# A change to a kernel

A Trainium2 kernel in Tile. Each change is traced through the code before it is run; then its result is given, and at the end why.

## The inputs

From the reference program:

~~~python
kernel_name = 'mk_cond_seq_d2_seqx_r4_4821d2'
~~~

The reference program's inputs, by name, type and shape:

~~~text
x: float32 [8, 512, 256]
cond_256: float32 [8, 64]
L0_cond_norm_w: float32 [256, 64]
L0_cond_up_w: float32 [2048, 256]
L0_cond_down_w: float32 [256, 1024]
L1_cond_attn_gamma_w: float32 [256, 64]
L1_cond_attn_beta_w: float32 [256, 64]
L1_cond_W_q: float32 [256, 256]
L1_cond_W_k: float32 [256, 256]
L1_cond_W_v: float32 [256, 256]
L1_cond_W_o: float32 [256, 256]
L1_cond_attn_alpha_w: float32 [256, 64]
L1_cond_ffn_gamma_w: float32 [256, 64]
L1_cond_ffn_beta_w: float32 [256, 64]
L1_cond_gate_w: float32 [1024, 256]
L1_cond_hidden_w: float32 [1024, 256]
L1_cond_out_w: float32 [256, 1024]
L1_cond_out_b: float32 [256]
L1_cond_ffn_alpha_w: float32 [256, 64]
~~~

## The kernel

This version passes the check below. Parts that the changes do not touch are left out, as marked.

~~~python
import heapq
import math
from contextlib import ExitStack
import concourse.bass as bass
import concourse.tile as tile
from concourse import mybir
from concourse._compat import with_exitstack
from concourse.masks import make_identity
F32 = mybir.dt.float32
BF16 = mybir.dt.bfloat16
F32R = mybir.dt.float32r
# ... lines 12 to 17 stand in the diff
P = 128
B, S, D, C = 8, 512, 256, 64
FF = 1024
NT = S // P
NC = D // P
NF = FF // P
DH = 16
H = D // DH
EPS = 1e-6
MAGIC = 12582912.0
class Val:
    __slots__ = ("pool", "slot", "writers", "readers", "touch", "left", "end")
    def __init__(self, pool=None):
        self.pool, self.slot = pool, None
        self.writers, self.readers = [], []
# ... lines 33 to 39 stand in the diff
    PATIENCE = 1.0
# ... lines 41 to 48 stand in the diff
        for v in reads:
            deps.update(v.writers)
            v.readers.append(o.n)
        for v in writes:
            deps.update(v.writers)
            deps.update(v.readers)
            v.writers, v.readers = [o.n], []
        deps.discard(o.n)
        o.deps = deps
        o.vals = list(dict.fromkeys([*writes, *reads, *also]))
        for v in o.vals:
            v.touch += 1
        o.users, o.waiting, o.ready, o.end = [], len(deps), 0.0, None
        for d in deps:
            self.ops[d].users.append(o.n)
        self.ops.append(o)
        return o
    def order(self):
        never = float("inf")
        until = {}
        free = {e: 0.0 for e in ("PE", "ACT", "DVE", "POOL", "SP")}
        cand = {e: [] for e in free}
        mode, run = "full", 0.0
        marks = {None}
        out, events = [], [0.0]
        for o in self.ops:
            for v in o.vals:
                v.left = v.touch
            if not o.waiting:
                cand[o.engine].append(o)
        queue = {p: [] for p in self.pools if p != "fill"}
        seen = set()
        for o in sorted(self.ops, key=lambda o: (o.at, o.n)):
            for v in o.vals:
                if v.pool in queue and v not in seen:
                    seen.add(v)
                    queue[v.pool].append(v)
        def place(o):
            got, taken, when = [], set(), 0.0
            for v in o.vals:
                if v.pool is None or v.slot is not None:
                    continue
                if v.pool in queue and v not in queue[v.pool][: len(self.pools[v.pool])]:
                    return never, None
                best, slot = never, None
                for s in self.pools[v.pool]:
                    if taken.isdisjoint(s):
                        t = max(until.get(x, 0.0) for x in s)
                        if t < best:
                            best, slot = t, s
                if slot is None:
                    return never, None
                when = max(when, best)
                got.append((v, slot))
                taken.update(slot)
            return when, got
        while events:
# ... lines 106 to 109 left out
            while again:
                again = False
                for e in free:
# ... lines 113 to 115 left out
                    late = e == "PE" and run > self.RUN
                    for o in sorted(cand[e], key=lambda o: (late and o.gate is not None, o.at, o.n)):
# ... lines 118 to 121 left out
                        if when <= now + 1e-9:
                            if soon and o.mode != mode and soon[1].mode != o.mode:
                                ways = self.SWITCH[o.mode] + (soon[1].mode == mode) * self.SWITCH[mode]
# ... lines 125 to 128 left out
                        if when < never:
                            heapq.heappush(events, when)
                            if e == "PE" and soon is None and when <= now + 1.0:
                                soon = when, o
                    if pick is None:
                        continue
# ... lines 135 to 142 left out
                    marks.add(o.mark)
                    o.end = now + o.cost
                    if e == "PE":
                        if o.mode != mode:
                            o.end += self.SWITCH[o.mode]
                            mode = o.mode
                        run = 0.0 if mode == "rows" else run + o.cost * (o.gate is not None)
                    free[e] = o.end
                    heapq.heappush(events, o.end)
                    out.append(o)
                    again = True
                    for v in o.vals:
                        v.left -= 1
                        v.end = max(v.end, o.end)
                        if v.left == 0 and v.slot is not None:
                            for x in v.slot:
                                until[x] = v.end
# ... lines 160 to 166 stand in the diff
        assert len(out) == len(self.ops), "the plan is stuck"
        return out
def mm(n, k=1):
    return k * (4 * n / 2.4 + 6) / 1e3
def act(n):
    return (n / 1.2 + 125) / 1e3
def dve(n):
    return (n / 0.96 + 115) / 1e3
def pool(n):
    return (2.3 * n + 100) / 1e3
# ... lines 177 to 179 left out
def two_layers(ctx: ExitStack, tc: tile.TileContext, x, cond_t, cond_w, up_t, down_t, qkvo_t, gh_t, out_t, out_b, out):
    nc = tc.nc
    ve, se, pe, gp, sp = nc.vector, nc.scalar, nc.tensor, nc.gpsimd, nc.sync
    const = ctx.enter_context(tc.tile_pool(name="const", bufs=1))
    stat = ctx.enter_context(tc.tile_pool(name="stat", bufs=4))
    dram = ctx.enter_context(tc.tile_pool(name="dram", bufs=1, space=DRAM))
    banks_pool = ctx.enter_context(tc.tile_pool(name="banks", bufs=1, space=PSUM))
    banks = banks_pool.tile([P, 8, S], F32, name="banks")
    a4 = const.tile([P, 12, 2 * S], F32, name="a4")
    a2 = const.tile([P, 20, S], F32, name="a2")
    aq = const.tile([P, 12, S], F32R, name="aq")
# ... lines 191 to 196 stand in the diff
        "hl0": [("4", 10)],
        "htp": [("4", 8)],
        "xn": [("4", 5)],
        "ht": [("4", 6), ("4", 7)],
        "es": [("4", i) for i in (0, 1, 2, 3)],
        "zn": [("4", 8), ("4", 9)],
        "hl": [("4", i) for i in (4, 10, 11)],
        "htw": [("4", 9)],
        "wup": [("2", i) for i in range(8)],
# ... lines 206 to 209 left out
        "gt": [("2", i) for i in range(10)],
        "t": [("2", 10), ("2", 11)],
        "hid": [("2", 12), ("2", 13)],
        "w": [("2", 14), ("2", 15), ("2", 16)],
        "zc": [("2", 17), ("2", 18)],
        "s": [("2", 19)],
        "al": [("al", 0), ("al", 1)],
# ... lines 217 to 224 stand in the diff
    plan = Plan(pools)
    def mem(v):
        kind, i = v.slot[0]
        arena = {"b": banks, "4": a4, "2": a2, "q": aq, "al": als, "ob": obs}[kind]
        n = len(v.slot)
        return arena[:, i, :] if n == 1 else arena[:, i : i + n, :]
    ct = const.tile([C, B], F32, name="ct")
    magic = const.tile([P, 1], F32, name="magic")
    qkvo = const.tile([P, NC, 4, D], F32, name="qkvo")
    gh = const.tile([P, NC, 2, FF], F32, name="gh")
    wout = const.tile([P, NF, D], F32, name="wout")
    ob = const.tile([P, D], F32, name="ob")
    als = const.tile([P, 2, 2 * D], F32, name="als")
    obs = const.tile([P, 2, D], F32, name="obs")
    ald = dram.tile([B, 2 * D], F32, name="ald")
    x1 = const.tile([P, B, NT, D], F32, name="x1")
    vts = const.tile([P, 2, NT, H, 32], F32, name="vts")
    hld = dram.tile([2, NC, 2, 8, 4, DH, S], F32, name="hld")
    zd = dram.tile([2, NC, 2, P, S], F32, name="zd")
    rd = dram.tile([2, NC, 8, S], F32, name="rd")
    tops = const.tile([P, 2, 4, NT], F32, name="tops")
    rest = const.tile([P, 2, 4, NT], F32, name="rest")
    thirds = const.tile([P, 2, NT, P], BF16, name="thirds")
    shifts = const.tile([P, 2, S], BF16, name="shifts")
    pick = const.tile([P, 2, P], BF16, name="pick")
    cvec = const.tile([P, 5, NC, B], F32, name="cvec")
    ident = const.tile([P, P], F32, name="ident")
    ones = const.tile([P, P], F32, name="ones")
    part = const.tile([P, NF], F32, name="part")
    mean = const.tile([P, 1], F32, name="mean")
    rec = const.tile([P, NC, S // DH], F32, name="rec")
    power = const.tile([P, NT], F32, name="power")
    inv = const.tile([P, 1], F32, name="inv")
    sums = const.tile([P, B, NT], F32, name="sums")
    rstds = const.tile([P, B, NT], F32, name="rstds")
    V = {n: Val() for n in ("ct", "qkvo", "gh", "wout", "ob", "ald", "cvec", "const", "part", "mean", "inv", "gelu", "scale")}
# ... lines 261 to 263 left out
    vx1 = [[Val() for _ in range(NT)] for _ in range(B)]
    vvt = [Val(), Val()]
    vrec = [Val(), Val()]
    vrd = [Val(), Val()]
    vtop = [Val(), Val()]
    vthird = [Val(), Val()]
    vshift = [Val(), Val()]
    vhld = [[[[Val() for _ in range(4)] for _ in range(2)] for _ in range(NC)] for _ in range(2)]
    vzd = [[Val() for _ in range(NC)] for _ in range(2)]
    op = plan.op
# ... lines 274 to 279 stand in the diff
    def load(name, dst, src, at, cost=0.6, gate=None):
        op("SP", cost, lambda: sp.dma_start(out=dst(), in_=src), writes=[V[name]], at=at, gate=gate)
    load_x(0, -90)
    load("ct", lambda: ct, cond_t, -89)
    load("nw", lambda: mem(V["nw"])[:C, :D], cond_w[:, :D], -88)
    wup, up_v = {}, up_t.rearrange("(c p) f -> p c f", p=P)
    def load_up(c, k):
        v = wup[c, k] = Val("wup")
        op("SP", dma(256), lambda: sp.dma_start(out=mem(v), in_=up_v[:, c, k * 512 : (k + 1) * 512]), writes=[v], at=-80)
    for k in (2, 0, 3, 1):
        for c in range(NC):
            load_up(c, k)
    load(
        "wd",
        lambda: mem(V["wd"]).rearrange("p a (f d) -> p (a f) d", d=D),
# ... lines 295 to 298 left out
    load("cw", lambda: mem(V["cw"]).rearrange("p a b -> p (a b)")[:C, : 7 * D], cond_w, -50, dma(450))
    for c in range(NC):
        load("qkvo", lambda c=c: qkvo[:, c], qkvo_t[c * P : (c + 1) * P].rearrange("p (s d) -> p s d", s=4),
             50 + 5 * c, dma(512), ("up", 1, c))
    for c in range(NC):
        for s in range(2):
            load("gh", lambda c=c, s=s: gh[:, c, s], gh_t[c * P : (c + 1) * P, s * FF : (s + 1) * FF],
                 80 + 20 * c + 5 * s, dma(512), ("up", 2 + c, s))
    for k in range(2):
        load("wout", lambda k=k: wout[:, 4 * k : 4 * k + 4],
             out_t[4 * k * P : (4 * k + 4) * P].rearrange("(c p) d -> p c d", p=P), 160 + 5 * k, dma(512), ("up", 4, k))
    load("ob", lambda: ob, out_b.partition_broadcast(P), 170, gate=("up", 4, 2))
    row = const.tile([P, 1], I32, name="row")
    pair = const.tile([P, 1], F32, name="pair")
    def constants():
        make_identity(nc, ident)
        gp.memset(ones, 1.0)
        gp.memset(power, -0.5)
        gp.memset(magic, -MAGIC)
        gp.iota(row, pattern=[[0, 1]], base=0, channel_multiplier=1)
    def constants2():
        ve.tensor_scalar(row, row, 60, None, op0=ALU.bitwise_and)
# ... lines 321 to 365 left out
        reads=[V["wd"]], writes=[V["part"]], at=9,
# ... lines 367 to 369 left out
        reads=[V["part"], V["const"]], writes=[pmean], at=9,
# ... lines 371 to 373 left out
        "DVE", 1.2, lambda: ve.tensor_scalar(wd_flat(), wd_flat(), inv, MAGIC, op0=ALU.mult, op1=ALU.add),
        reads=[V["inv"]], writes=[V["wd"]], at=9,
    )
    op(
        "DVE", 1.2, lambda: ve.tensor_scalar(wd_flat(), wd_flat(), MAGIC, -1.0, op0=ALU.subtract, op1=ALU.max),
        writes=[V["wd"]], at=9,
    )
    for k in range(2):
        op(
            "DVE", 0.7,
            lambda k=k: ve.tensor_scalar(
# ... lines 385 to 388 left out
    def norm(src, vsrc, scale, bias, name, at, step, pool="ht", gated=False):
        vs = Val()
        ssq = [None]
        def squares():
            ssq[0] = stat.tile([P, NT], F32, tag="ssq", name=f"ssq_{name}")
        junk, vjunk = Val("xn"), None
        xn = junk
        for t in range(NT):
            def square(t=t):
                if t == 0:
                    squares()
                ve.scalar_tensor_tensor(
                    mem(xn)[:, t * D : (t + 1) * D], in0=src()[:, t, :], scalar=1.0, in1=src()[:, t, :],
                    op0=ALU.mult, op1=ALU.mult, accum_out=ssq[0][:, t : t + 1],
                )
            op("DVE", 0.43, square, reads=[vsrc[t]], writes=[vs, xn], at=at)
        rstd = [None]
        def root():
            ms = stat.tile([P, NT], F32, tag="ms", name=f"ms_{name}")
            gp.tensor_scalar(ms, ssq[0], 1.0 / D, EPS, op0=ALU.mult, op1=ALU.add)
            rstd[0] = stat.tile([P, NT], F32, tag="rstd", name=f"rstd_{name}")
            gp.tensor_tensor(rstd[0], ms, power, op=ALU.pow)
        op("POOL", 1.2, root, writes=[vs], at=at)
        for t in range(NT):
            op(
                "DVE", 0.35,
                lambda t=t: ve.tensor_scalar(
                    mem(xn)[:, t * D : (t + 1) * D], src()[:, t, :], rstd[0][:, t : t + 1], None, op0=ALU.mult
                ),
# ... lines 418 to 423 stand in the diff
                for t in range(NT):
                    pe.transpose(
                        mem(pt)[:, t * P : (t + 1) * P], mem(xn)[:, t * D + c * P : t * D + (c + 1) * P], ident
# ... lines 427 to 433 stand in the diff
                lambda c=c, pt=pt: se.activation(
                    mem(ht)[:, c * S : (c + 1) * S], mem(pt), AF.Identity, bias=bias(c), scale=scale(c)
                ),
                reads=[pt, V["cvec"]], writes=[ht], at=at + (2 + c) * step,
            )
        return ht
    LATE = 2
    L0 = 35.0
    T0 = L0 * (B - LATE)
# ... lines 443 to 447 left out
    def fill(s):
        return T0 + STEP * (s + 0.55)
    def after(place):
        s = math.floor((place - T0) / STEP - 0.55 + 1e-6)
        return min(s, 16 * B - 1) if s >= 0 else None
    vrstd = [Val() for _ in range(B)]
    def norm0(b):
        at, step = (-20.0, 0.1) if b == 0 else (L0 * b - 26, 4)
        junk = Val("xn")
        def square(t):
            se.activation(
                mem(junk)[:, t * D : (t + 1) * D], x1[:, b, t, :], AF.Square, accum_out=sums[:, b, t : t + 1]
            )
        for t in range(NT):
            op("ACT", 0.45, lambda t=t: square(t), reads=[vx1[b][t]], writes=[junk, vrstd[b]], at=at + 2)
        def root():
            gp.tensor_scalar(sums[:, b], sums[:, b], 1.0 / D, EPS, op0=ALU.mult, op1=ALU.add)
            gp.tensor_tensor(rstds[:, b], sums[:, b], power, op=ALU.pow)
        op("POOL", 1.2, root, writes=[vrstd[b]], at=at + 2)
        ht = Val("htw" if b == B - 1 else "ht")
        for c in range(NC):
            pt = Val("fill")
            def transposes(c=c, pt=pt):
                for t in range(NT):
                    pe.transpose(mem(pt)[:, t * P : (t + 1) * P], x1[:, b, t, c * P : (c + 1) * P], ident)
            op("PE", 0.5, transposes, reads=[*vx1[b], V["const"]], writes=[pt], at=at + (2 + c) * step, also=[ht])
            op(
                "ACT", 0.65,
                lambda c=c, pt=pt: se.activation(
                    mem(ht)[:, c * S : (c + 1) * S], mem(pt), AF.Identity, scale=cvec[:, 0, c, b : b + 1]
                ),
                reads=[pt, V["scale"]], writes=[ht], at=at + (2 + c) * step,
            )
        return ht
    def up_tile(b, t, ht, at, late=False):
        h = Val("hw" if late else "h")
        gs = [Val("g"), Val("g")]
        us = {}
# ... lines 486 to 492 stand in the diff
        def gelu(*js):
# ... lines 494 to 527 stand in the diff
        def top():
            st["top"] = stat.tile([P, 1], F32, tag="top", name=f"top_{b}_{t}")
            ve.tensor_reduce(st["top"], mem(h), AX.X, ALU.max, apply_absolute_value=True)
        def scales():
            st["t127"] = stat.tile([P, 1], F32, tag="t127", name=f"t127_{b}_{t}")
            ve.tensor_scalar(st["t127"], st["top"], 1e-5, 1.0 / 127.0, op0=ALU.max, op1=ALU.mult)
            st["sc"] = stat.tile([P, 1], F32, tag="sc", name=f"sc_{b}_{t}")
            ve.reciprocal(st["sc"], st["t127"])
            st["back"] = stat.tile([P, 1], F32, tag="back", name=f"back_{b}_{t}")
            ve.tensor_scalar(st["back"], st["t127"], mean, None, op0=ALU.mult)
        op("DVE", 1.2, top, reads=[h], writes=[vst], at=a8)
        op("DVE", 0.6, scales, reads=[V["mean"]], writes=[vst], at=a8)
        op(
            "DVE", 0.7, lambda: ve.tensor_scalar(mem(h), mem(h), st["sc"], MAGIC, op0=ALU.mult, op1=ALU.add),
# ... lines 542 to 544 left out
        op(
            "ACT", act(1024), lambda: se.activation(mem(q).bitcast(BF16), mem(h), AF.Identity, bias=magic),
            reads=[h], writes=[q], at=a8,
        )
        op(
            "DVE", 0.35,
            lambda: ve.tensor_scalar(
# ... lines 552 to 555 left out
        qt, py = Val("qt"), Val("fill")
        def qtrans():
            sp.dma_start_transpose(
                mem(qt).bitcast(BF16).rearrange("p (f t) -> p f t", f=NF), mem(q).bitcast(BF16)
            )
        def down():
            i = mem(qt).bitcast(BF16)
            for f in range(NF):
                w = mem(wq[f // 4]).bitcast(BF16)[:, (f % 4) * D : (f % 4 + 1) * D]
                (quarters if late else pe.matmul)(
                    mem(py)[:, :D], i[:, f * P : (f + 1) * P], w, start=f == 0, stop=f == NF - 1
                )
        op("SP", 1.5, qtrans, reads=[q], writes=[qt], at=a8)
        op("PE", 0.9, down, reads=[qt, *wq], writes=[py], at=a14, gate=after(a14) if late else None,
           mode="columns" if late else "full")
        op(
            "DVE", 0.42,
            lambda: ve.scalar_tensor_tensor(
                x1[:, b, t, :], in0=mem(py)[:, :D], scalar=st["back"], in1=x1[:, b, t, :],
                op0=ALU.mult, op1=ALU.add,
            ),
            reads=[py, vst], writes=[vx1[b][t]], at=a14,
        )
    hts = {0: norm0(0)}
    for b in range(B - LATE):
        load_x(b + 2, L0 * b + 1, ("up", b, 0))
        hts[b + 1] = norm0(b + 1)
        for t in range(NT):
            up_tile(b, t, hts[b], L0 * b + L0 / 4 * t)
    units = [(b, c, j) for b in range(B) for c in range(NC) for j in range(2)]
    val, shifted = {}, {}
    def project(b, at, places):
        ht = norm(
# ... lines 589 to 607 stand in the diff
                    ve.tensor_tensor(mem(hl)[:, S:].bitcast(F32R), mem(pp), mem(hl)[:, :S], op=ALU.subtract)
                def send(l, k, hl=hl, c=c, s=s):
                    sp.dma_start(out=hld[b % 2, c, s, :, k], in_=mem(hl)[:, l * S : (l + 1) * S])
                op("ACT", act(512), high, reads=[pp], writes=[hl], at=a)
                op("DVE", dve(512), low, reads=[pp], writes=[hl], at=a)
# ... lines 613 to 641 stand in the diff
        for s in range(2):
            def fetch(s=s):
                sp.dma_start(
                    out=mem(w)[:, 2 * s : 2 * s + 2, :].bitcast(F32),
                    in_=hld[b % 2, c, s, 4 * j : 4 * j + 4].rearrange("(p e) k d s -> (e k d) p s", e=2),
                )
            op("SP", dma(512), fetch, reads=vhld[b % 2][c][s], writes=[w], at=at)
    def tile_of(m, s, p, e):
        return mem(val["qk", m])[64 * e : 64 * e + 64, 2 * s + p, :]
    def half_step(s, p):
        now = s if 0 <= s < 4 * len(units) else None
        then = s + LEAD if s + LEAD < 4 * len(units) else None
        at = when(s + HALF * p)
        if now is not None:
            n, kc = divmod(now, 4)
            sc = Val("sc")
            def scores():
                for e in range(2):
                    r = slice(64 * e, 64 * e + 64)
                    pe.matmul(mem(sc)[:, e, :], pick[r, p, :], shifts[r, n % 2, :], start=True, stop=False)
                for e in range(2):
                    pe.matmul(
                        mem(sc)[:, e, :], tile_of(n, 1, p, e)[:, kc * P : (kc + 1) * P], tile_of(n, 0, p, e),
                        start=False, stop=True,
                    )
            op(
                "PE", 0.43, scores, reads=[val["qk", n], vshift[n % 2], V["const"]], writes=[sc], at=at, mode="rows",
                mark=None if p else s,
            )
        if then is not None:
            m, qc = divmod(then, 4)
            pm = Val("pm")
            def maxima():
                for e in range(2):
                    pe.matmul(
                        mem(pm)[:, e, :], tile_of(m, 0, p, e)[:, qc * P : (qc + 1) * P], tile_of(m, 1, p, e),
# ... lines 678 to 695 left out
        at = when(4 * m - LEAD + 3 + HALF)
# ... lines 697 to 727 left out
    def gather(n):
        b, c, j = units[n]
        pa, zc = val["pa", n], Val("zc")
        at = when(4 * n + 5.1)
# ... lines 732 to 738 left out
        zn, s = val["zn", b], Val("s")
        def z_of():
            return mem(zn)[:, c * S : (c + 1) * S]
# ... lines 742 to 744 left out
        op(
            "SP", 0.6,
            lambda: sp.dma_start(out=r, in_=blocks()[:, DH, :].rearrange("h (k s) -> h k s", k=DH)),
            reads=[d], writes=[vr], at=at,
        )
        op("SP", dma(256), lambda: sp.dma_start(out=z_of(), in_=blocks()[:, :DH, :]), reads=[d], writes=[zn], at=at)
        op("DVE", 0.35, lambda: ve.reciprocal(r, r), writes=[vr], at=at)
        op(
            "SP", 0.6, lambda: sp.dma_start(out=rd[b % 2, c].rearrange("h (k s) -> h k s", k=DH), in_=r),
            reads=[vr], writes=[vrd[c]], at=at,
        )
        op(
            "SP", dma(256),
            lambda: sp.dma_start(out=mem(s), in_=rd[b % 2, c].unsqueeze(1).to_broadcast([8, DH, S])),
            reads=[vrd[c]], writes=[s], at=at,
        )
        op(
            "POOL", pool(512), lambda: gp.tensor_tensor(z_of(), z_of(), mem(s), op=ALU.mult),
            reads=[s], writes=[zn], at=at + 2,
        )
    def load_gates(b):
        v = val["al", b] = Val("al")
        op(
            "SP", 0.6, lambda: sp.dma_start(out=mem(v), in_=ald[b].partition_broadcast(P)),
            reads=[V["ald"]], writes=[v], at=when(16 * b + 8), gate=16 * b + 4,
        )
        o = val["ob", b] = Val("ob")
        op(
            "POOL", 0.7, lambda: gp.tensor_tensor(mem(o), ob, mem(v)[:, D:], op=ALU.mult),
            reads=[v, V["ob"]], writes=[o], at=when(16 * b + 9),
# ... lines 775 to 805 stand in the diff
            lambda: x1[:, b], vx1[b], lambda c: cvec[:, 3, c, b : b + 1], lambda c: cvec[:, 4, c, b : b + 1],
            f"c{b}", at, 0.5, gated=b < B - 1,
        )
        al, o = val["al", b], val["ob", b]
        for u in range(NT // 2):
            xs = x1[:, b, 2 * u : 2 * u + 2, :]
            op(
                "POOL", pool(512),
                lambda xs=xs: gp.tensor_tensor(xs, xs, mem(o).unsqueeze(1).to_broadcast([P, 2, D]), op=ALU.add),
                reads=[o], writes=vx1[b][2 * u : 2 * u + 2], at=at + 5,
# ... lines 816 to 837 stand in the diff
                reads=[ps[0], V["gelu"]], writes=[t], at=a,
            )
            op(
                "DVE", dve(512) + 0.05,
                lambda t=t, i=ps[0]: ve.scalar_tensor_tensor(
                    mem(t), in0=mem(t), scalar=1.0, in1=mem(i), op0=ALU.add, op1=ALU.mult
                ),
                reads=[ps[0]], writes=[t], at=a,
            )
            op(
                "ACT", act(512), lambda h=hid, i=ps[1]: se.activation(mem(h), mem(i), AF.Identity, scale=0.5),
                reads=[ps[1]], writes=[hid], at=a,
            )
            op(
                "POOL", pool(512), lambda t=t, h=hid, g=gt: gp.tensor_tensor(mem(g), mem(t), mem(h), op=ALU.mult),
                reads=[t, hid], writes=[gt], at=a,
# ... lines 854 to 883 stand in the diff
        load_unit(m, T0 - 60 + 2 * m)
    hts[B - 1] = norm0(B - 1)
    for s in range(-LEAD, 4 * len(units)):
        w, k = divmod(s, 16)
        m, qc = divmod(s + LEAD + 4, 4)
        if qc == 0 and 2 <= m < len(units):
# ... lines 890 to 898 left out
        if w >= 0 and k == 0 and w + 1 < B:
            project(w + 1, fill(s - 1), [fill(s + d) for d in (1, 3, 6, 9, 11, 13)])
        if s == 0:
            for n in range(LATE * NT):
                b, t = B - LATE + n // NT, n % NT
                up_tile(b, t, hts[b], lambda i, n=n: fill((0.5 + 2.05 * n if n < LATE * NT - 1 else 17.5) + i), True)
        if w >= 0 and k == 8:
            load_gates(w)
        if w >= 1 and k == 0:
            d = s + 2.5 + 0.8 * (w - 1)
            project_out(w - 1, fill(d))
            swiglu(w - 1, fill(d), d + 2.5, fill, PACE)
    weigh(4 * len(units) - 1)
    gather(len(units) - 1)
    project_out(B - 1, when(16 * B))
    swiglu(B - 1, when(16 * B), 16 * B + 9, when)
    with tc.manual_schedule():
        for o in plan.order():
            o.fn()
# ... lines 918 to 921 left out
):
# ... lines 923 to 942 left out
    args = [
        nc.dram_tensor(f"in_{name}_dram", a.shape, mybir.dt.from_np(a.dtype), kind="ExternalInput").ap()
        for name, a in arrays.items()
    ]
    args.append(nc.dram_tensor("out_0_dram", (B, S, D), F32, kind="ExternalOutput").ap())
# ... lines 948 to 951 left out
~~~

## The check

Each version is built for the chip and then run in the instruction-level simulator with its race detector on. The run must end, and the outputs must be finite and agree with the reference within bounds. A version can fail by a data race, a semaphore race, a deadlock, NaN or inf, wrong values, a read of memory that it has not written, or a refusal by the build. The simulator fills memory that was never written with NaN and refuses most reads of bytes that still belong to an earlier tile. Tile gives a tile its slot at its first write; tiles of one tag take their slots in the order in which the code first writes them, while other ready work may be reordered; a deadlock over slots is found when the kernel is built. The race detector takes semaphore waits and drains, with what follows from them, as order. Queue order serves between TensorE's matmuls and transposes, except in the row-tile case below; on another engine it does not order a compute instruction's write after an earlier compute instruction's read, whatever the distance. It also counts as data races, when nothing orders them, two engines on one PSUM bank and 32-partition quadrant, reads included; two matmuls from different row tiles of one tiling mode into one bank and quadrant; and two Pool instructions in which different Q7 cores both read or both write the same 16 partitions, the cores being counted from each operand's start partition. A wait on an engine's compute instruction covers its earlier compute instructions. Most reads of SBUF or PSUM bytes last written under another tensor's name are refused, padding included.

## Change 1, to the kernel above

~~~diff
--- before.py
+++ after.py
@@ -12,6 +12,7 @@
 I32 = mybir.dt.int32
 AF = mybir.ActivationFunctionType
 ALU = mybir.AluOpType
+SYNC = mybir.DependencyInfo(mybir.DependencyClass.Sync, mybir.DependencyReason.DATA)
 AX = mybir.AxisListType
 PSUM = bass.MemoryType.PSUM
 DRAM = bass.MemoryType.DRAM
@@ -33,7 +34,7 @@
         self.touch, self.left, self.end = 0, 0, 0.0
 class Op:
     __slots__ = ("engine", "cost", "fn", "deps", "vals", "at", "n", "users", "waiting", "ready", "end", "mode",
-                 "gate", "mark")
+                 "gate", "mark", "synced")
 class Plan:
     LATENCY = {"PE": 0.25, "ACT": 0.12, "DVE": 0.10, "POOL": 0.15, "SP": 2.5}
     SWITCH = {"full": 0.2, "rows": 0.12, "columns": 0.12}
@@ -41,8 +42,9 @@
     RUN = 4.5
     def __init__(self, pools):
         self.pools, self.ops = pools, []
-    def op(self, engine, cost, fn, reads=(), writes=(), at=0.0, also=(), mode="full", gate=None, mark=None):
+    def op(self, engine, cost, fn, reads=(), writes=(), at=0.0, also=(), mode="full", gate=None, mark=None, synced=False):
         o = Op()
+        o.synced = synced
         o.gate, o.mark = gate, mark
         o.engine, o.cost, o.fn, o.at, o.n, o.mode = engine, cost, fn, at, len(self.ops), mode
         deps = set()
@@ -160,7 +162,7 @@
                     for u in o.users:
                         w = self.ops[u]
                         w.waiting -= 1
-                        late = self.LATENCY[e] * (w.engine != e or e in ("SP", "DVE"))
+                        late = self.LATENCY[e] * (w.engine != e or e in ("SP", "DVE") or w.synced)
                         w.ready = max(w.ready, o.end + late)
                         if not w.waiting:
                             cand[w.engine].append(w)
@@ -191,6 +193,7 @@
     pools = {
         "u": [("b", i) for i in range(4)],
         "fill": [("b", i) for i in (7, 5, 6)],
+        "two": [("b", i) for i in (7, 6, 5, 3, 2)],
         "acc": [("b", 4)],
         "h": [("4", i) for i in (0, 1, 2, 3)],
         "hw": [("4", i) for i in (11, 4)],
@@ -217,8 +220,9 @@
         "ob": [("ob", 0), ("ob", 1)],
     }
     pools = {k: [(s,) for s in v] for k, v in pools.items()}
-    pools["sc"] = [(("b", 0), ("b", 1)), (("b", 5), ("b", 6))]
-    pools["pm"] = [(("b", 2), ("b", 3))]
+    pools["sc"] = [(("b", i), ("b", i + 1)) for i in (0, 5, 2)]
+    pools["pm"] = [(("b", i), ("b", i + 1)) for i in (2, 5, 0)]
+    pools["tp"] = [(("b", i), ("b", i + 1)) for i in (5, 2, 0)]
     pools["wd"] = [tuple(("2", i) for i in (10, 11, 12, 13))]
     pools["qk"] = [tuple(("q", 4 * i + j) for j in range(4)) for i in range(3)]
     pools["cw"] = [(("4", 8), ("4", 9))]
@@ -274,6 +278,27 @@
     def quarters(o, w, r, start, stop):
         for i in range(4):
             pe.matmul(o[32 * i : 32 * i + 32, :], w[:, 32 * i : 32 * i + 32], r, start=start, stop=stop)
+    def twins(outs, left, right, n, cost, per, reads, at, also):
+        gate = after(at)
+        last = {}
+        for half in range(2):
+            for k in range(0, n, per):
+                def part(half=half, k=k):
+                    for i in range(k, k + per):
+                        for e in range(2):
+                            o = e ^ half
+                            r = slice(64 * e, 64 * e + 64)
+                            m = pe.matmul(
+                                outs[o](), left(o, i)[r], right(o, i)[r],
+                                start=half == 0 and i == 0, stop=half == 1 and i == n - 1,
+                            )
+                            if half and i == 0:
+                                tc.add_manual_dep(m.ins, last[1].ins.name, SYNC, reason="another tile of rows")
+                                tc.add_manual_dep(m.ins, last[0].ins.name, SYNC, reason="another tile of rows")
+                            elif not half:
+                                last[e] = m
+                op("PE", cost * per, part, reads=reads(k, k + per), writes=also[0], at=at, also=also[1], gate=gate, mode="rows",
+                   synced=half == 1 and k == 0)
     def load_x(b, at, gate=None):
         src = x[b].rearrange("(t p) d -> p t d", p=P)
         op("SP", dma(512), lambda: sp.dma_start(out=x1[:, b], in_=src), writes=vx1[b], at=at, gate=gate)
@@ -418,6 +443,29 @@
                 reads=[vs, vsrc[t]], writes=[xn], at=at + step,
             )
         ht = Val(pool)
+        if gated:
+            pt = Val("tp")
+            def halves():
+                for c in range(NC):
+                    for t in range(NT):
+                        for e in range(2):
+                            r = slice(64 * e, 64 * e + 64)
+                            pe.transpose(
+                                mem(pt)[:, e, (c * NT + t) * 64 : (c * NT + t + 1) * 64],
+                                mem(xn)[r, t * D + c * P : t * D + (c + 1) * P], ident[r, r],
+                            )
+            op("PE", 1.1, halves, reads=[xn, V["const"]], writes=[pt], at=at + 2 * step, also=[ht], gate=after(at), mode="rows")
+            for c in range(NC):
+                op(
+                    "ACT", 0.65,
+                    lambda c=c: se.activation(
+                        mem(ht)[:, c * S : (c + 1) * S].rearrange("p (t e q) -> p e t q", t=NT, e=2),
+                        mem(pt)[:, :, c * 256 : (c + 1) * 256].rearrange("p e (t q) -> p e t q", t=NT),
+                        AF.Identity, bias=bias(c), scale=scale(c),
+                    ),
+                    reads=[pt, V["cvec"]], writes=[ht], at=at + (2 + c) * step,
+                )
+            return ht
         for c in range(NC):
             pt = Val("fill")
             def transposes(c=c, pt=pt):
@@ -427,7 +475,6 @@
                     )
             op(
                 "PE", 0.5, transposes, reads=[xn, V["const"]], writes=[pt], at=at + (2 + c) * step, also=[ht],
-                gate=after(at) if gated else None,
             )
             op(
                 "ACT", 0.65,
@@ -486,7 +533,7 @@
         def up(*parts):
             for half, j in parts:
                 for c in range(NC):
-                    (quarters if late else pe.matmul)(
+                    pe.matmul(
                         mem(us[half, j]), mem(ht)[:, c * S + t * P : c * S + (t + 1) * P], mem(wup[c, 2 * half + j]),
                         start=c == 0, stop=c == NC - 1,
                     )
@@ -494,34 +541,42 @@
             for j in js:
                 se.activation(mem(gs[j]), mem(us[1, j]), AF.Gelu, scale=rstds[:, b, t : t + 1])
         first = Val()
-        order = [[(1, 0), (1, 1)], [(0, 0)], [(0, 1)]] if late else [[(1, 0)], [(0, 0)], [(1, 1)], [(0, 1)]]
+        order = [[(1, 0), (1, 1)], [(0, 0), (0, 1)]] if late else [[(1, 0)], [(0, 0)], [(1, 1)], [(0, 1)]]
         for n, parts in enumerate(order):
             for p in parts:
-                us[p] = Val("fill" if late else "u")
+                us[p] = Val("two" if late else "u")
             half, js = parts[0][0], [j for _, j in parts]
-            place = at((n + 1) // 2) if late else at + 4 * (n // 2)
-            op(
-                "PE", mm(512, 2 * len(parts)), lambda parts=parts: up(*parts),
-                reads=[ht, *(wup[c, 2 * half + j] for j in js for c in range(NC)), *([] if half else [first])],
-                writes=[us[p] for p in parts] + ([first] if half else []), at=place, also=[*(gs[j] for j in js), h], gate=after(place) if late else None,
-                mark=None if n or late else ("up", b, t),
-                mode="columns" if late else "full",
-            )
+            place = at(n) if late else at + 4 * (n // 2)
+            if late:
+                twins(
+                    [lambda p=p: mem(us[p]) for p in parts],
+                    lambda o, c: mem(ht)[:, c * S + t * P : c * S + (t + 1) * P],
+                    lambda o, c, half=half: mem(wup[c, 2 * half + o]), NC, mm(512), 1,
+                    lambda k, l, half=half, js=js: [ht, *(wup[c, 2 * half + j] for j in js for c in range(k, l)), *([] if half else [first])],
+                    place, ([us[p] for p in parts] + ([first] if half else []), [*(gs[j] for j in js), h]),
+                )
+            else:
+                op(
+                    "PE", mm(512, 2 * len(parts)), lambda parts=parts: up(*parts),
+                    reads=[ht, *(wup[c, 2 * half + j] for j in js for c in range(NC)), *([] if half else [first])],
+                    writes=[us[p] for p in parts] + ([first] if half else []), at=place, also=[*(gs[j] for j in js), h],
+                    mark=None if n else ("up", b, t),
+                )
             if half:
                 op(
                     "ACT", act(512) * len(js) + 2.6 * late, lambda js=js: gelu(*js), reads=[vrstd[b], *(us[p] for p in parts)],
                     writes=[gs[j] for j in js] + ([] if late else [V["gelu"]]), at=place,
                 )
                 continue
-            j = js[0]
-            op(
-                "DVE", dve(512),
-                lambda v=us[0, j], g=gs[j], j=j: ve.scalar_tensor_tensor(
-                    mem(h)[:, j * 512 : (j + 1) * 512], in0=mem(v), scalar=rstds[:, b, t : t + 1], in1=mem(g),
-                    op0=ALU.mult, op1=ALU.mult,
-                ),
-                reads=[us[0, j], gs[j], vrstd[b]], writes=[h], at=place,
-            )
+            for j in js:
+                op(
+                    "DVE", dve(512),
+                    lambda v=us[0, j], g=gs[j], j=j: ve.scalar_tensor_tensor(
+                        mem(h)[:, j * 512 : (j + 1) * 512], in0=mem(v), scalar=rstds[:, b, t : t + 1], in1=mem(g),
+                        op0=ALU.mult, op1=ALU.mult,
+                    ),
+                    reads=[us[0, j], gs[j], vrstd[b]], writes=[h], at=place,
+                )
         a8, a12, a14 = (at(2), at(2), at(3)) if late else (at + 8, at + 12, at + 14)
         st = {}
         vst = Val()
@@ -589,19 +644,27 @@
             lambda: x1[:, b], vx1[b], lambda c: cvec[:, 1, c, b : b + 1], lambda c: cvec[:, 2, c, b : b + 1],
             f"b{b}", at, 1.0, "htp" if b == 0 else "ht", b > 0,
         )
-        n = 0
         for c in range(NC):
+            pps = [Val("two" if b else "fill") for _ in range(2)]
+            hls = [Val("hl0" if b == 0 else "hl") for _ in range(2)]
+            if b:
+                a = places[2 * c]
+                twins(
+                    [lambda v=v: mem(v) for v in pps],
+                    lambda s, k, c=c: qkvo[:, k, s, c * P : (c + 1) * P],
+                    lambda s, k: mem(ht)[:, k * S : (k + 1) * S], NC, mm(512), 1,
+                    lambda k, l: [ht, V["qkvo"]], a, (pps, hls),
+                )
             for s in range(2):
-                pp, hl = Val("fill"), Val("hl0" if b == 0 else "hl")
-                a = places[n]
-                for k in range(NC):
+                pp, hl = pps[s], hls[s]
+                a = places[2 * c + s * (b == 0)]
+                for k in range(NC if b == 0 else 0):
                     def proj(c=c, s=s, pp=pp, k=k):
-                        (quarters if b else pe.matmul)(
+                        pe.matmul(
                             mem(pp), qkvo[:, k, s, c * P : (c + 1) * P], mem(ht)[:, k * S : (k + 1) * S],
                             start=k == 0, stop=k == NC - 1,
                         )
-                    op("PE", mm(512), proj, reads=[ht, V["qkvo"]], writes=[pp], at=a, also=[hl], gate=after(a),
-                       mode="columns" if b else "full")
+                    op("PE", mm(512), proj, reads=[ht, V["qkvo"]], writes=[pp], at=a, also=[hl])
                 def high(pp=pp, hl=hl):
                     se.activation(mem(hl)[:, :S].bitcast(F32R), mem(pp), AF.Identity)
                 def low(pp=pp, hl=hl):
@@ -613,29 +676,37 @@
                 for k in range(4):
                     l = (k // 2, k % 2)[s]
                     op("SP", dma(256), lambda f=send, l=l, k=k: f(l, k), reads=[hl], writes=[vhld[b % 2][c][s][k]], at=a)
-                n += 1
         for u in range(NT // 2):
-            pv = Val("fill")
-            def values(t, u=u, pv=pv):
-                for k in range(NC):
-                    (quarters if b else pe.matmul)(
-                        mem(pv)[:, t * D : (t + 1) * D],
-                        mem(ht)[:, k * S + (2 * u + t) * P : k * S + (2 * u + t + 1) * P],
-                        qkvo[:, k, 2, :], start=k == 0, stop=k == NC - 1,
-                    )
-            def place_v(t, u=u, pv=pv):
-                i = mem(pv)[:, t * D : (t + 1) * D].rearrange("p (h d) -> p h d", h=H)
-                o = vts[:, b % 2, 2 * u + t, :, :DH]
+            a = places[4 + u]
+            pvs = [Val("two" if b else "fill") for _ in range(2)]
+            if b:
+                twins(
+                    [lambda v=v: mem(v)[:, :D] for v in pvs],
+                    lambda t, k, u=u: mem(ht)[:, k * S + (2 * u + t) * P : k * S + (2 * u + t + 1) * P],
+                    lambda t, k: qkvo[:, k, 2, :], NC, mm(256), NC, lambda k, l: [ht, V["qkvo"]], a, (pvs, []),
+                )
+            for t in range(2):
+                pv = pvs[t]
+                def values(t=t, u=u, pv=pv):
+                    for k in range(NC):
+                        pe.matmul(
+                            mem(pv)[:, :D],
+                            mem(ht)[:, k * S + (2 * u + t) * P : k * S + (2 * u + t + 1) * P],
+                            qkvo[:, k, 2, :], start=k == 0, stop=k == NC - 1,
+                        )
+                def place_v(t=t, u=u, pv=pv):
+                    i = mem(pv)[:, :D].rearrange("p (h d) -> p h d", h=H)
+                    o = vts[:, b % 2, 2 * u + t, :, :DH]
+                    if t == 0:
+                        se.activation(o, i, AF.Identity)
+                    else:
+                        ve.tensor_copy(o, i)
+                if b == 0:
+                    op("PE", mm(256, 2), values, reads=[ht, V["qkvo"]], writes=[pv], at=a)
                 if t == 0:
-                    se.activation(o, i, AF.Identity)
+                    op("ACT", act(256), place_v, reads=[pv], writes=[vvt[b % 2]], at=a)
                 else:
-                    ve.tensor_copy(o, i)
-            a = places[4 + u]
-            for t in range(2):
-                op("PE", mm(256, 2), lambda f=values, t=t: f(t), reads=[ht, V["qkvo"]], writes=[pv], at=a, gate=after(a),
-                   mode="columns" if b else "full")
-            op("ACT", act(256), lambda f=place_v: f(0), reads=[pv], writes=[vvt[b % 2]], at=a)
-            op("DVE", dve(256), lambda f=place_v: f(1), reads=[pv], writes=[vvt[b % 2]], at=a)
+                    op("DVE", dve(256), place_v, reads=[pv], writes=[vvt[b % 2]], at=a)
     def load_unit(m, at):
         b, c, j = units[m]
         w = val["qk", m] = Val("qk")
@@ -775,31 +846,42 @@
         )
     def project_out(b, at):
         zn, al = val["zn", b], val["al", b]
+        if b < B - 1:
+            for u in range(NT // 2):
+                pos, ws = [Val("two"), Val("two")], [Val("w"), Val("w")]
+                twins(
+                    [lambda v=v: mem(v)[:, :D] for v in pos],
+                    lambda t, c, u=u: mem(zn)[:, c * S + (2 * u + t) * P : c * S + (2 * u + t + 1) * P],
+                    lambda t, c: qkvo[:, c, 3, :], NC, mm(256), NC, lambda k, l: [zn, V["qkvo"]], at, (pos, ws),
+                )
+                for t in range(2):
+                    gate_and_add(b, [2 * u + t], pos[t], ws[t], al, 0, at)
+            return
         for u in range(NT // 2):
             po, w = Val("fill"), Val("w")
             def proj(t, u=u, po=po):
                 for c in range(NC):
                     a = c * S + (2 * u + t) * P
-                    (pe.matmul if b == B - 1 else quarters)(
+                    pe.matmul(
                         mem(po)[:, t * D : (t + 1) * D], mem(zn)[:, a : a + P], qkvo[:, c, 3, :],
                         start=c == 0, stop=c == NC - 1,
                     )
             for t in range(2):
-                op("PE", mm(256, 2), lambda f=proj, t=t: f(t), reads=[zn, V["qkvo"]], writes=[po], at=at, also=[w], gate=after(at),
-                   mode="full" if b == B - 1 else "columns")
-            gate_and_add(b, u, po, w, al, 0, at)
-    def gate_and_add(b, u, po, w, al, k, at):
+                op("PE", mm(256, 2), lambda f=proj, t=t: f(t), reads=[zn, V["qkvo"]], writes=[po], at=at, also=[w], gate=after(at))
+            gate_and_add(b, [2 * u, 2 * u + 1], po, w, al, 0, at)
+    def gate_and_add(b, ts, po, w, al, k, at):
+        n = len(ts)
+        def rows(v):
+            return mem(v)[:, : n * D].rearrange("p (t d) -> p t d", t=n)
         def gate():
             ve.tensor_tensor(
-                mem(w).rearrange("p (t d) -> p t d", t=2), mem(po).rearrange("p (t d) -> p t d", t=2),
-                mem(al)[:, k * D : (k + 1) * D].unsqueeze(1).to_broadcast([P, 2, D]), op=ALU.mult,
-            )
-        op("DVE", dve(512), gate, reads=[po, al], writes=[w], at=at)
-        xs = x1[:, b, 2 * u : 2 * u + 2, :]
-        op(
-            "POOL", pool(512),
-            lambda: gp.tensor_tensor(xs, xs, mem(w).rearrange("p (t d) -> p t d", t=2), op=ALU.add),
-            reads=[w], writes=vx1[b][2 * u : 2 * u + 2], at=at,
+                rows(w), rows(po), mem(al)[:, k * D : (k + 1) * D].unsqueeze(1).to_broadcast([P, n, D]), op=ALU.mult
+            )
+        op("DVE", dve(n * D), gate, reads=[po, al], writes=[w], at=at)
+        xs = x1[:, b, ts[0] : ts[0] + n, :]
+        op(
+            "POOL", pool(n * D), lambda: gp.tensor_tensor(xs, xs, rows(w), op=ALU.add),
+            reads=[w], writes=vx1[b][ts[0] : ts[0] + n], at=at,
         )
     def swiglu(b, at, first, place, stride=1.0):
         ht = norm(
@@ -816,22 +898,23 @@
             )
         gts = []
         for f in range(NF):
-            ps = []
             t, hid, gt = Val("t"), Val("hid"), Val("gt")
-            for s in range(2):
-                pg = Val("fill")
+            ps = [Val("fill" if b == B - 1 else "two") for _ in range(2)]
+            a = place(first + f * stride)
+            if b < B - 1:
+                twins(
+                    [lambda v=v: mem(v) for v in ps],
+                    lambda s, c, f=f: gh[:, c, s, f * P : (f + 1) * P], lambda s, c: mem(ht)[:, c * S : (c + 1) * S],
+                    NC, mm(512), 1, lambda k, l: [ht, V["gh"]], a, (ps, [t, hid, gt]),
+                )
+            for s in range(2 if b == B - 1 else 0):
                 for c in range(NC):
-                    def up(s=s, f=f, pg=pg, c=c):
-                        (pe.matmul if b == B - 1 else quarters)(
+                    def up(s=s, f=f, pg=ps[s], c=c):
+                        pe.matmul(
                             mem(pg), gh[:, c, s, f * P : (f + 1) * P], mem(ht)[:, c * S : (c + 1) * S],
                             start=c == 0, stop=c == NC - 1,
                         )
-                    op(
-                        "PE", mm(512), up, reads=[ht, V["gh"]], writes=[pg], at=place(first + f * stride),
-                        gate=after(place(first + f * stride)), also=[(t,), (hid, gt)][s],
-                        mode="full" if b == B - 1 else "columns",
-                    )
-                ps.append(pg)
+                    op("PE", mm(512), up, reads=[ht, V["gh"]], writes=[ps[s]], at=a, gate=after(a), also=[(t,), (hid, gt)][s])
             a = place(first + f * stride)
             op(
                 "ACT", act(512), lambda t=t, i=ps[0]: se.activation(mem(t), mem(i), AF.Tanh, scale=0.5),
@@ -854,30 +937,42 @@
             )
             gts.append(gt)
         first += NF * stride
+        def store(ts, at):
+            n = len(ts)
+            op(
+                "SP", 0.6,
+                lambda: sp.dma_start(
+                    out=out[b, ts[0] * P : (ts[0] + n) * P, :].rearrange("(t p) d -> p t d", p=P),
+                    in_=x1[:, b, ts[0] : ts[0] + n, :],
+                ),
+                reads=vx1[b][ts[0] : ts[0] + n], at=at,
+            )
         for u in range(NT // 2):
+            if b < B - 1:
+                pos, ws = [Val("two"), Val("two")], [Val("w"), Val("w")]
+                a = place(first + 2 * u * stride)
+                twins(
+                    [lambda v=v: mem(v)[:, :D] for v in pos],
+                    lambda t, f, u=u: mem(gts[f])[:, (2 * u + t) * P : (2 * u + t + 1) * P],
+                    lambda t, f: wout[:, f, :], NF, mm(256), 2,
+                    lambda k, l: [*gts[k:l], V["wout"]], a, (pos, ws),
+                )
+                for t in range(2):
+                    gate_and_add(b, [2 * u + t], pos[t], ws[t], al, 1, a)
+                store([2 * u, 2 * u + 1], a)
+                continue
             po, w = Val("fill"), Val("w")
             for t in range(2):
                 for f in range(NF):
                     def down(t=t, u=u, po=po, f=f):
-                        (pe.matmul if b == B - 1 else quarters)(
+                        pe.matmul(
                             mem(po)[:, t * D : (t + 1) * D], mem(gts[f])[:, (2 * u + t) * P : (2 * u + t + 1) * P],
                             wout[:, f, :], start=f == 0, stop=f == NF - 1,
                         )
-                    op(
-                        "PE", mm(256), down, reads=[gts[f], V["wout"]], writes=[po],
-                        at=place(first + (2 * u + t) * stride), also=[w],
-                        gate=after(place(first + (2 * u + t) * stride)),
-                        mode="full" if b == B - 1 else "columns",
-                    )
-            gate_and_add(b, u, po, w, al, 1, place(first + (2 * u + 1) * stride))
-            op(
-                "SP", 0.6,
-                lambda u=u: sp.dma_start(
-                    out=out[b, 2 * u * P : (2 * u + 2) * P, :].rearrange("(t p) d -> p t d", p=P),
-                    in_=x1[:, b, 2 * u : 2 * u + 2, :],
-                ),
-                reads=vx1[b][2 * u : 2 * u + 2], at=place(first + (2 * u + 1) * stride),
-            )
+                    a = place(first + (2 * u + t) * stride)
+                    op("PE", mm(256), down, reads=[gts[f], V["wout"]], writes=[po], at=a, also=[w], gate=after(a))
+            gate_and_add(b, [2 * u, 2 * u + 1], po, w, al, 1, place(first + (2 * u + 1) * stride))
+            store([2 * u, 2 * u + 1], place(first + (2 * u + 1) * stride))
     PACE = 1.2
     project(0, T0 - 120, [T0 - 110 + 8 * n for n in range(6)])
     for m in range(2):
~~~

### Trace

1. The diff, hunk by hunk.
- `SYNC` constant; `Op.synced` adds planned latency only.
- Pools: new `"two"` (banks 7, 6, 5, 3, 2), new `"tp"` (pairs 5-6, 2-3, 0-1); `sc` and `pm` get three pairs each.
- `twins`: two outputs in two banks, contraction split in two row tiles of 64 partitions, manual edges.
- `norm`, gated: 16 transposes of [64,128] into a bank pair, two 4-D activations.
- `up_tile`, late: `twins` replaces `quarters`; two DVE products.
- `project`, b>0: q/k and values through `twins`; each value tile gets its own bank.
- `project_out`, `gate_and_add`: `twins`, one token tile per call.
- `swiglu`: up and down through `twins`; `store` helper.

2. `twins` by hand, n=2, per=1, with `o = e ^ half`. Rows 0:64 are e=0, rows 64:128 are e=1.
- half 0, i=0: e0 to bank A (start), e1 to bank B (start).
- half 0, i=1: e0 to A, e1 to B. `last[0]` and `last[1]` end as these two.
- half 1, i=0: e0 to B, e1 to A, both with edges on `last[1]` and `last[0]`.
- half 1, i=1: e0 to B (stop), e1 to A (stop).
Is each sum whole? A receives (i,e) = (0,0), (1,0), (0,1), (1,1), with `left(o,i)[r]` and `right(o,i)[r]` cut by the same r, so 256 contraction rows. B is the mirror. One `start` per bank, and A and B are distinct slots through `taken`. For n=8, per=2, k runs 0, 2, 4, 6 and the count is 16 matmuls per bank. The values are right.

3. Does a row tile write a bank the other tile may still be writing? The Trainium skill, "PSUM — Partial Sum Buffer", says different row tiles must not write one bank at once and software has to order them. At the swap, the e0 matmul into B follows the e1 matmul into B, and `add_manual_dep(m.ins, last[1].ins.name, SYNC)` orders it. The e1 matmul into A has its edge on `last[0]`. A wait on `last[e]` covers the earlier TensorE instructions. At half 1, i≥1, e0 writes B; the last e1 write to B was in half 0. That matmul carries no edge itself but is issued behind the one that waited, so it follows from that wait. All parts write `also[0]`, so the plan chains them and `last` is filled before use. The argument order (waiting instruction, then name of the earlier) is that of `issue_after`-style edges and points backward in time. The swap is closed by these two lines.

4. Reuse of a bank by the next value. `until[x] = v.end` frees a bank after its last reader, and emission follows start order, so the reader on ACT or DVE is emitted before the new first matmul. `banks` is one tile, so Tile makes that matmul wait for the reader, which waited for the old value's last matmul. Example: `scores` ends with e0 in bank 5, then exp reads it, then a twin's e1 matmul starts bank 5 after that read. Every `"two"` value has a reader: `gelu` or the DVE product, `high`/`low`, `place_v`, `gate`, Tanh and Identity. The readers of `pm` are in lines left out. The chain holds for the printed ones.

5. `halves`. `mem(pt)` is [P,2,512]. Row tile e writes only bank e of the pair, columns `(c*NT+t)*64`: 0 for (0,0), 256 for (1,0), 448:512 for (1,3). All 512 columns of both banks are written, with no cross-tile sharing. The input is `xn[r, t*256+c*128 : +128]`, [64,128], so the output is [128,64]. `ident[r, r]` starts at the same partition as the input and is a 64×64 identity. Nothing accumulates. The activation reads `pt[p, e, c*256 + t*64 + q]` and writes `ht[p, c*512 + t*128 + e*64 + q]`, which is token t*128+64e+q of feature block c. Both patterns have three free dims, and the input spans two banks, which the Trainium skill, "Advanced Engine Details and Errata", allows for one instruction on trn2. Both readers are on ACT. The layout equals the old one.

6. `up_tile`, late. Order is [(1,0),(1,1)] then [(0,0),(0,1)]; `o` equals j, so `wup[c, 2*half+o]` matches `us[half,o]`. `reads(k,k+per)` is evaluated inside the call, with the current `half`. `first` is written by all four gate ops and read by the value ops. `at(0)` and `at(1)` precede `at(2)`. Both column halves of `h` get written by the `for j in js` loop.

7. `project`. For b=0, places are `places[2c+s]` as before and the loop runs NC times. `pvs` are now two `"fill"` values of 256 columns each, written and read at `[:, :D]`. For b>0 ACT reads `pvs[0]` and DVE reads `pvs[1]`, different banks. `high` and `low` share one bank across ACT and DVE, serialised by Tile's bank tracking and chained by `writes=[hl]`. `gate_and_add` with n=1 reads `po[:, :256]` and `w[:, :256]`, both freshly written; `w[:, 256:]` is never read. `store` reads both `vx1` entries after the adds.

8. Can the plan stick? A twin op needs two `"two"` banks and its `also` values at once: two `hl` of three slots, two `w` of three, both `g`. Within a pool other than `"fill"` the queue rule admits only the first values in `at` order; the removal from the queue is in lines left out. Ordering in `"two"`: values of one twin are adjacent, five slots. `w`: `project_out` takes 2+2 of 3 slots; the second pair waits until the first `w` is added on Pool, which needs only the first twin. `hl`: c=1 waits for the sends of c=0. `gt`: 8 of 10 slots, as before. Banks: `sc`, `pm` and `tp` need pairs, and bank 0-1 is never taken by `"two"`. A held `"two"` value waits on its own parts and readers, whose outputs, where they need a slot, were reserved through `also`; in the down twin the later parts also wait on their `gts`. The late value twin needs two further banks, while the gate banks are released by `gelu` independently. `sc` holders wait on `es` slots and `pm` holders on their reductions, the latter needing no twin. A twin's gate `after(at)` is the same for all its parts, so none stalls midway on its gate. `halves` reserves `ht` together with the pair. No cycle appears in the printed lines.

9. Space: no new tile; the arenas are unchanged. The twins' matmul outputs are 512 or 256 fp32 columns in one bank, on 128 partitions from partition 0.

10. Weighing. No fault is certain. The riskiest new access is the half-1 matmul into a bank last written by the other row tile, closed by the two `add_manual_dep(..., SYNC)` lines; the i≥1 matmuls rely on that wait carrying along the TensorE queue. The residual risks are a row-tile race there, a stuck plan in omitted lines, or a refusal of the 64-row transpose. The forecast is a pass.

Verdict before the run: it passes the check (chance of passing: 69 in 100).

### Result

The version failed with a data race.

~~~text
PsumBankConflict: PSUM bank conflict (core 0): PE WRITE(banks_66) and the earlier PE WRITE(banks_66) both use PSUM bank 2, partitions 0-31, and nothing orders them: the earlier instruction is PE instruction #724 and engine PE is only synchronized with PE instructions through #714. PSUM collision: two Tensor Engine matmuls from different row tiles (stationary operands at SBUF partitions 64 and 0, tiling mode 64x128) write the same PSUM bank quadrant (partitions 0-127 and 0-127) without ordering. The PE array runs different row tiles of one tiling mode concurrently; on trn2 this is NRT error 1004 (PSUM_COLLISION) at 4 or more fp32 columns per matmul and silently wrong sums at 1-2 columns.
Prior Instruction I-1246 :  PE Matmult out=[dt.float32@banks_66_set+1024:[[4096, 128], [1, 512]]] in=[dt.float32@a2_68_set+657920:[[10240, 64], [1, 512]], dt.float32@a4_67_set+793088:[[12288, 64], [1, 128]]] start_tensor_calc=False stop_tensor_calc=False tile_size=(64, 128) tile_position=(64, 0) 
Current Instruction I-1257 :  PE Matmult out=[dt.float32@banks_66_set+1024:[[4096, 128], [1, 512]]] in=[dt.float32@a2_68_set+2048:[[10240, 64], [1, 512]], dt.float32@a4_67_set+6144:[[12288, 64], [1, 128]]] start_tensor_calc=False stop_tensor_calc=False tile_size=(64, 128) tile_position=(0, 0) 
~~~

## Trying a fix

Step 3 of the trace named this hazard and took it as closed. I-1246 is `half` 0, `i` 1, `e` 1 of the first gate twin; I-1257 is `half` 1, `i` 0, `e` 0. Both write bank 2. PE is synchronized only through #714, so neither manual edge gave a wait on #724 or its neighbour. A repair needs a wait that exists: a DVE read between the halves.

~~~diff
--- before.py
+++ after.py
@@ -281,21 +281,17 @@
     def twins(outs, left, right, n, cost, per, reads, at, also):
         gate = after(at)
-        last = {}
         for half in range(2):
             for k in range(0, n, per):
                 def part(half=half, k=k):
+                    if half and k == 0:
+                        ve.tensor_copy(inv[:1, :1], outs[1]()[:1, :1])
                     for i in range(k, k + per):
                         for e in range(2):
                             o = e ^ half
                             r = slice(64 * e, 64 * e + 64)
-                            m = pe.matmul(
+                            pe.matmul(
                                 outs[o](), left(o, i)[r], right(o, i)[r],
                                 start=half == 0 and i == 0, stop=half == 1 and i == n - 1,
                             )
-                            if half and i == 0:
-                                tc.add_manual_dep(m.ins, last[1].ins.name, SYNC, reason="another tile of rows")
-                                tc.add_manual_dep(m.ins, last[0].ins.name, SYNC, reason="another tile of rows")
-                            elif not half:
-                                last[e] = m
                 op("PE", cost * per, part, reads=reads(k, k + per), writes=also[0], at=at, also=also[1], gate=gate, mode="rows",
                    synced=half == 1 and k == 0)
~~~

The copy waits for the last matmul of half 0, which writes `outs[1]`; the first matmul of half 1 writes that bank and waits for the copy. All later ones queue behind it. `inv` costs no space and its printed use lies far before any twin; a later use in left-out lines would read a wrong value. A refused mid-group PSUM read, a stuck plan or a second race are the other risks. A pass is more likely than not. Chance of passing: 72 in 100.

The patched version stopped with an error in the simulator.

~~~text
RuntimeError: Attempt to read from psum tensor banks_66 but that data is in the middle of an accumulation group. 
~~~

### A second try, on top of the first

The bank conflict does not show in this run, which stops earlier or elsewhere, so it does not prove the first cause. The first patch fell short in its means: `tensor_copy` out of `outs[1]()` reads `banks_66` between the halves, when the matmuls have had `start` but `stop` comes only at `half == 1`, `i == n - 1`. The simulator refuses that read. The wait has to come without touching PSUM. The last matmul of half 0 is `e` 1, `i` n - 1 and reads `left(1, n - 1)`; the first of half 1 is `e` 0, `i` 0 and reads `left(1, 0)`, both in SBUF. A DVE copy of one column of the former onto itself must wait for that read, and a second one on the latter must precede the next matmul. Both operands stay live through half 1 in every printed call.

~~~diff
--- before.py
+++ after.py
@@ -285,5 +285,6 @@
                 def part(half=half, k=k):
                     if half and k == 0:
-                        ve.tensor_copy(inv[:1, :1], outs[1]()[:1, :1])
+                        for i in (n - 1, 0):
+                            ve.tensor_copy(left(1, i)[:, :1], left(1, i)[:, :1])
                     for i in range(k, k + per):
                         for e in range(2):
~~~

Matmul n - 1 of row tile 1, then the first copy, then the second copy, then the first matmul of half 1: the outer two links are a write after a read and a read after a write across engines, and a wait on the second DVE copy covers the first. Values stay the same, since each fp32 column is copied onto itself, and no space is added. Left are a second fault hidden so far and a stuck slot; a pass is more likely than not. Chance of passing: 72 in 100.

The patched version passed the check.

The run bears out that the DVE copies supply the missing order and that the unfinished group is no longer read; no bank conflict shows. The patched version was not run on a chip. The patch cures the fault in `twins`, so at every caller, keeping the row-tile scheme. It makes the second half's first matmul wait for the first half's last, which is the order that the two manual edges were meant to give, and adds two DVE copies per twin that the plan does not count. One sentence of the try goes too far: in the down twin of `u` 1, `gts[0]` has its last planned reader in the `k == 0` part of half 1, so it need not stay live through the whole half. The copies stand in that same part, so they still meet it live.

## Why change 1 failed

The deciding rule comes from the Trainium skill, "PSUM — Partial Sum Buffer": different row tiles writing one bank and quadrant must be ordered by software. The two manual edges have both ends on TensorE and produced no semaphore wait; likely Tile took them as met by queue order. `scores` is safe because tile e always writes `mem(sc)[:, e, :]`. Before the change these matmuls ran through `quarters`, with no row tiles to take turns.

The first try met a second rule, the simulator's: PSUM data in the middle of an accumulation group may not be read. The same page says that hardware allows such a read when it is synchronised, so that refusal shows a limit of the check and not a fault of the order.

On a chip the run would be harmed if the two overlap: that page gives error 1004 from 4 fp32 columns, and these write 512 (not run).

The trace in hindsight. Step 3 reached the right place and closed it wrongly: "`add_manual_dep(m.ins, last[1].ins.name, SYNC)` orders it" and "The swap is closed by these two lines." It assumed that an edge named `SYNC` becomes a semaphore wait. The check accepts only waits and drains across row tiles, so the open question was whether Tile emits a wait between two TensorE instructions, and nothing printed said that it does. The claim that a later half-1 matmul "follows from that wait" falls with it, though it holds once a real wait stands there, as in the patched version. Step 10 rightly called this the riskiest new access but repeated the closure and left a row-tile race only as a residual risk. The bank sequence and counts of step 2 hold.

To carry over. When matmuls from different row tiles of one tiling mode take turns on one PSUM bank and quadrant, check that a real wait or drain, or a chain of them, separates them; a manual dependency with both ends on TensorE gave none here, while a chain of data dependencies through instructions on another engine did.
